# A change to a kernel

A Trainium2 kernel in Tile for eight cores. Each change is traced through the code before it is run; then its result is given, and at the end why.

## The inputs

From the reference program:

~~~python
kernel_name = 'mk_adj_ffn_d1_adj_r2_beff75'
_drawn_inputs = setup_float32
def setup_float32(seed: int=0):
    np.random.seed(seed)
    _w = jnp.asarray
    def _rec_inputs():
        import jax
        import jax.numpy as jnp
        _gk = jax.random.key(0)
        x = -0.0002928 + 1 * jax.random.normal(jax.random.fold_in(_gk, 1), (4096, 256), jnp.float32)
        _a = jax.random.bernoulli(jax.random.fold_in(_gk, 2), 0.000488281, (4096, 4096))
        _a = jnp.logical_or(_a, jnp.swapaxes(_a, -1, -2))
        _a = jnp.logical_or(_a, jnp.eye(4096, dtype=bool))
        _af = _a.astype(jnp.float32)
        _af = _af * jax.random.uniform(jax.random.fold_in(_gk, 3), (4096, 4096), jnp.float32, 0.05, 5.41998)
        adj = _af
        return (x, adj)
    x, adj = _rec_inputs()
    def _L0_gnn_setup():
        import jax, jax.numpy as jnp
        import numpy as np
        N = 4096
        D = 256
        EPS = 1e-12
        key = jax.random.key(0)
        k1, k2 = jax.random.split(key)
        cur = jax.random.normal(k1, (N, D), dtype=jnp.float32)
        incidence_m = jax.random.normal(k2, (N, N), dtype=jnp.float32)
        return {'cur': cur, 'incidence_m': incidence_m}
    _L0_gnn_all = _L0_gnn_setup()
    _L0_gnn_in = {k: v for k, v in _L0_gnn_all.items() if k in ()}
    del _L0_gnn_all
    def _L0_ffn_setup():
        import jax, jax.numpy as jnp
        import numpy as np
        MAX_THRESHOLD = 0.25
        B, S, D, E = (8, 2048, 256, 8)
        key = jax.random.key(0)
        ks = jax.random.split(key, 5)
        scale = 1.0 / np.sqrt(D)
        return {'inputs': jax.random.normal(ks[0], (B, S, D), dtype=jnp.float32), 'W_gate': jax.random.normal(ks[1], (D, E), dtype=jnp.float32) * scale, 'b_gate': jnp.zeros((E,), dtype=jnp.float32), 'W_thr': jax.random.normal(ks[2], (D, 1), dtype=jnp.float32) * scale, 'b_thr': jnp.zeros((1,), dtype=jnp.float32), 'W_exp': jax.random.normal(ks[3], (E, D, D), dtype=jnp.float32) * scale, 'b_exp': jnp.zeros((E, D), dtype=jnp.float32)}
    _L0_ffn_all = _L0_ffn_setup()
    _L0_ffn_in = {k: v for k, v in _L0_ffn_all.items() if k in ('W_gate', 'b_gate', 'W_thr', 'b_thr', 'W_exp', 'b_exp')}
    del _L0_ffn_all
    return {'x': x, 'adj': adj, 'L0_ffn_W_gate': _L0_ffn_in['W_gate'], 'L0_ffn_b_gate': _L0_ffn_in['b_gate'], 'L0_ffn_W_thr': _L0_ffn_in['W_thr'], 'L0_ffn_b_thr': _L0_ffn_in['b_thr'], 'L0_ffn_W_exp': _L0_ffn_in['W_exp'], 'L0_ffn_b_exp': _L0_ffn_in['b_exp']}
def setup_float32(seed=0):
    import zlib
    import numpy as np
    out = dict(_drawn_inputs(seed))
    spreads = {'L0_ffn_b_gate': (0.0, 0.1), 'L0_ffn_b_exp': (0.0, 0.1)}
    factors = {}
    for name, (base, spread) in spreads.items():
        noise = np.random.default_rng([zlib.crc32(name.encode()), seed]).standard_normal(out[name].shape)
        drawn = base * np.exp(spread * noise) if base else spread * noise
        out[name] = jnp.asarray(drawn.astype(out[name].dtype))
    for name, factor in factors.items():
        out[name] = (out[name] * factor).astype(out[name].dtype)
    return out
def setup_inputs():
    return {k: jnp.asarray(v).astype(jnp.bfloat16) for k, v in setup_float32(0).items()}
~~~

## The kernel

This version passes the check below.

~~~python
from concourse import bass, mybir
from concourse.masks import make_identity
BF = mybir.dt.bfloat16
F32 = mybir.dt.float32
A = mybir.AluOpType
AF = mybir.ActivationFunctionType
AX = mybir.AxisListType
ET = mybir.EngineType
GROUP = [list(range(8))]
P, N, D, E = 128, 4096, 256, 8
T = 4
NB = N // P
YW = 258
H = N // 2
SPLIT = 2
WARM = 32
PARTS = 4
def input_shard_spec():
    rows = (("core_a", "core_b", "hbm"), None)
    return {"x": rows, "adj": rows}
def run(*lists):
    for i in range(max(len(l) for l in lists)):
        for l in lists:
            if i < len(l):
                l[i]()
class Net:
    def __init__(self, tc, ins, outs, pools):
        self.tc, self.nc, self.ins, self.out = tc, tc.nc, ins, outs[0]
        self.cp, self.ap, self.mp, self.tp, self.wp, self.pp = pools
        self.adjs, self.mks, self.hs, self.ats, self.accs = {}, {}, {}, {}, {}
        self.x1s, self.zs, self.zts, self.exs, self.gs, self.us, self.rws, self.oms = {}, {}, {}, {}, {}, {}, {}, {}
        self.nparts, self.pts, self.r2s, self.t2s = {}, {}, {}, {}
        self.prs, self.prevs, self.cs, self.dgs, self.uts, self.xbs, self.pss, self.sms, self.dus, self.ubs = {}, {}, {}, {}, {}, {}, {}, {}, {}, {}
    def alloc_adj(self):
        self.adjs = {k: [self.ap.tile([P, H], BF, name=f"adj{k}_{h}") for h in range(2)] for k in range(T)}
    def load_adj(self, k, h, lo=0, hi=H):
        self.nc.sync.dma_start(out=self.adjs[k][h][:, lo:hi], in_=self.ins["adj"][k * P:(k + 1) * P, h * H + lo:h * H + hi])
    def load_weights(self, eng):
        cp, ins = self.cp, self.ins
        self.wg = cp.tile([P, 2, E + 1], BF, name="wg")
        eng.dma_start(out=self.wg[:, :, 0:E], in_=ins["L0_ffn_W_gate"].rearrange("(k p) e -> p k e", p=P))
        eng.dma_start(out=self.wg[:, :, E:E + 1], in_=ins["L0_ffn_W_thr"].rearrange("(k p) e -> p k e", p=P))
        self.bg = cp.tile([1, E + 1], BF, name="bg")
        eng.dma_start(out=self.bg[:, 0:E], in_=ins["L0_ffn_b_gate"].rearrange("(o e) -> o e", o=1))
        eng.dma_start(out=self.bg[:, E:E + 1], in_=ins["L0_ffn_b_thr"].rearrange("(o e) -> o e", o=1))
        self.be = cp.tile([E, D], BF, name="be")
        eng.dma_start(out=self.be[:], in_=ins["L0_ffn_b_exp"][:, :])
        self.wx = cp.tile([P, 2, E, D], BF, name="wx")
        for k in range(2):
            eng.dma_start(out=self.wx[:, k], in_=ins["L0_ffn_W_exp"][:, k * P:(k + 1) * P, :].rearrange("e p f -> p e f"))
    def consts(self):
        nc, cp = self.nc, self.cp
        self.ident = cp.tile([P, P], BF, name="ident")
        make_identity(nc, self.ident[:])
        self.ones = cp.tile([1, P], BF, name="ones")
        nc.vector.memset(self.ones[:], 1.0)
        self.mhalf = cp.tile([P, T], F32, name="mhalf")
        nc.vector.memset(self.mhalf[:], -0.5)
        self.mone = cp.tile([P, 1], F32, name="mone")
        nc.vector.memset(self.mone[:], -1.0)
        self.eighth = cp.tile([P, 1], F32, name="eighth")
        nc.vector.memset(self.eighth[:], 0.125)
        self.warm = cp.tile([P, 1], F32, name="warm")
        nc.vector.memset(self.warm[:], 0.0)
        nc.scalar.activation(self.warm[:], self.warm[:], AF.Exp)
        self.ym = cp.tile([P, T, YW], BF, name="ym")
        nc.vector.memset(self.ym[:, :, D:YW], 1.0)
    def stats(self, xs):
        nc, cp = self.nc, self.cp
        self.xs = xs
        self.st = cp.tile([P, T, 6], F32, name="st")
        self.mv = cp.tile([P, T, 2], F32, name="mv")
        self.ve = cp.tile([P, T], F32, name="ve")
        self.rs = cp.tile([P, T], F32, name="rs")
        for t in range(T):
            nc.vector.bn_stats(self.st[:, t], xs[:, t])
    def moments(self):
        nc = self.nc
        for t in range(T):
            nc.vector.bn_aggr(self.mv[:, t], self.st[:, t])
        nc.vector.tensor_scalar(self.ve[:], self.mv[:, :, 1], 1e-5, None, A.add)
        nc.gpsimd.tensor_tensor(self.rs[:], self.ve[:], self.mhalf[:], A.pow)
    def norm_act(self, ts):
        nc = self.nc
        nb = self.cp.tile([P, T], F32, name="nb")
        nc.vector.scalar_tensor_tensor(nb[:], self.mv[:, :, 0], -1.0, self.rs[:], A.mult, A.mult)
        for t in ts:
            nc.scalar.activation(self.ym[:, t, 0:D], self.xs[:, t], AF.Identity, scale=self.rs[:, t:t + 1], bias=nb[:, t:t + 1])
    def norm(self, t):
        self.nc.vector.tensor_scalar(self.ym[:, t, 0:D], self.xs[:, t], self.mv[:, t, 0:1], self.rs[:, t:t + 1], A.subtract, A.mult)
    def warm_pe(self, n):
        pw = self.pp.tile([P, P], F32, name="pw", tag="pp")
        for _ in range(n):
            self.nc.tensor.matmul(pw[:], lhsT=self.ident[:], rhs=self.ident[:], start=True, stop=True)
    def count_part(self, k, h, lo=0, hi=H):
        if k not in self.cs:
            self.cs[k] = self.wp.tile([P, 4], F32, name="cs"), []
            self.mks[k] = [self.mp.tile([P, H], BF, name=f"mk{i}") for i in range(2)]
        cs, parts = self.cs[k]
        i = self.nparts[k] = self.nparts.get(k, -1) + 1
        parts.append(cs[:, i:i + 1])
        self.nc.vector.tensor_scalar(self.mks[k][h][:, lo:hi], self.adjs[k][h][:, lo:hi], 0.0, 0.0, A.is_gt, A.add, accum_out=parts[-1])
    def count_act(self, k, h, lo, hi):
        if k not in self.cs:
            self.cs[k] = self.wp.tile([P, 4], F32, name="cs"), []
            self.mks[k] = [self.mp.tile([P, H], BF, name=f"mk{i}") for i in range(2)]
        self.acount = self.wp.tile([P, 1], F32, name="ca")
        drop = self.cp.tile([P, hi - lo], BF, name="drop")
        m = self.mks[k][h][:, lo:hi]
        self.nc.vector.tensor_scalar(m, self.adjs[k][h][:, lo:hi], 0.0, None, A.is_gt)
        self.nc.scalar.activation(drop[:], m, AF.Copy, accum_out=self.acount[:])
    def count_half(self, k, h):
        self.count_part(k, h)
    def partial_degree(self, k):
        cs, parts = self.cs[k]
        self.nc.vector.tensor_scalar(cs[:, 3:4], parts[0], parts[1], self.acount[:], A.add, A.add)
        self.cs[k] = cs, [cs[:, 3:4], parts[2]]
    def degree(self, k):
        nc, wp = self.nc, self.wp
        parts = self.cs[k][1]
        cc = wp.tile([P, 1], F32, name="cc")
        nc.vector.tensor_scalar(cc[:], parts[0], parts[-1], 1e-24, A.add, A.max)
        hh = wp.tile([P, 1], F32, name="hh")
        nc.gpsimd.tensor_tensor(hh[:], cc[:], self.mhalf[:, 0:1], A.pow)
        self.hs[k] = hh
    def diag(self, k):
        dg = self.wp.tile([P, P], BF, name="dg")
        self.nc.vector.tensor_scalar(dg[:], self.ident[:], self.hs[k][:], None, A.mult)
        self.dgs[k] = dg
    def inc_ops(self, k, h, lo=0, hi=NB // 2):
        nc = self.nc
        m, a = (t[k][h][:, lo * P:hi * P] for t in (self.mks, self.adjs))
        return [
            lambda: nc.vector.tensor_scalar(m, a, 0.0, self.hs[k][:], A.is_gt, A.mult),
            lambda: nc.vector.tensor_tensor(a, a, m, A.add),
        ]
    def inc_act(self, k, h):
        nc = self.nc
        m, a = self.mks[k][h], self.adjs[k][h]
        nc.scalar.activation(m[:], m[:], AF.Copy, scale=self.hs[k][:])
        return lambda: nc.vector.tensor_tensor(a[:], a[:], m[:], A.add)
    def inc(self, *a):
        run(self.inc_ops(*a))
    def first_adj(self, h):
        nc = self.nc
        for t in range(T):
            self.pts[t, h] = pt = self.pp.tile([P, 4, P], F32, name="pt", tag="pp")
            for j in range(4):
                c = slice((4 * j + t) * P, (4 * j + t + 1) * P)
                nc.tensor.matmul(pt[:, j], lhsT=self.adjs[0][h][:, c], rhs=self.ident[:], start=j == 0, stop=False)
    def first_mask(self, t):
        nc = self.nc
        at = self.ats.setdefault(0, {})
        at[t] = self.tp.tile([P, 8, P], BF, name=f"at{t}")
        for h in range(2):
            pt = self.pts[t, h]
            for j in range(4):
                c = slice((4 * j + t) * P, (4 * j + t + 1) * P)
                nc.tensor.matmul(pt[:, j], lhsT=self.mks[0][h][:, c], rhs=self.dgs[0][:], start=False, stop=j == 3)
            nc.scalar.copy(at[t][:, 4 * h:4 * h + 4], pt[:])
    def first_main(self, t):
        nc = self.nc
        if t == 0:
            self.accs[0] = self.pp.tile([P, D + 1], F32, name="acc", tag="pp")
        for r in range(8):
            nc.tensor.matmul(self.accs[0][:], lhsT=self.ats[0][t][:, r], rhs=self.yas[t][:, r, 0:D + 1], start=t == 0 and r == 0, stop=t == T - 1 and r == 7)
    def flip_raw(self, k, q):
        nc = self.nc
        at = self.ats.setdefault(k, {})
        pt = self.pp.tile([P, 8, P], BF, name="ptb", tag="pp")
        for j in range(8):
            b = q * 8 + j
            c = slice((b % 16) * P, (b % 16 + 1) * P)
            nc.tensor.transpose(pt[:, j], self.adjs[k][b // 16][:, c], self.ident[:])
        at[q] = self.tp.tile([P, 8, P], BF, name=f"at{q}")
        return lambda: nc.scalar.copy(at[q][:], pt[:])
    def flip(self, k, qs):
        for q in qs:
            self.flip_raw(k, q)()
    def main(self, k, bs):
        nc = self.nc
        if 0 in bs:
            self.accs[k] = self.pp.tile([P, D + 1], F32, name="acc", tag="pp")
        acc = self.accs[k]
        for b in bs:
            nc.tensor.matmul(acc[:], lhsT=self.ats[k][b // 8][:, b % 8], rhs=self.yas[b % T][:, b // T, 0:D + 1], start=b == 0, stop=b == NB - 1)
    def gate_bias(self):
        pb = self.pp.tile([P, E + 1], F32, name="pb", tag="pp")
        self.nc.tensor.matmul(pb[:], lhsT=self.ones[:], rhs=self.bg[:], start=True, stop=True)
        self.bgb = self.cp.tile([P, E + 1], F32, name="bgb")
        self.nc.scalar.copy(self.bgb[:], pb[:])
    def resid_ops(self, k):
        nc, wp = self.nc, self.wp
        acc = self.accs[k]
        f = lambda name, w=1: wp.tile([P, w], F32, name=name)
        rd, x1, sx, sq, ss, v2, r2 = f("rd"), f("x1", D), f("sx"), f("sq", D), f("ss"), f("v2"), f("r2")
        z = wp.tile([P, D], BF, name="z")
        self.x1s[k], self.zs[k], self.r2s[k] = x1, z, r2
        def spread():
            nc.vector.tensor_scalar(v2[:], ss[:], 1.0 / D, 1e-5 * D * D, A.mult, A.add)
            nc.gpsimd.tensor_tensor(r2[:], v2[:], self.mhalf[:, 0:1], A.pow)
        return [
            lambda: nc.vector.reciprocal(rd[:], acc[:, D:D + 1]),
            lambda: nc.vector.scalar_tensor_tensor(x1[:], acc[:, 0:D], rd[:], self.xs[:, k], A.mult, A.add, accum_out=sx[:]),
            lambda: (
                nc.vector.tensor_scalar(z[:], x1[:], float(D), sx[:], A.mult, A.subtract),
                nc.scalar.activation(sq[:], x1[:], AF.Square, scale=-float(D), bias=sx[:], accum_out=ss[:]),
            ),
            spread,
        ]
    def center_x(self, k):
        self.xc = self.cp.tile([P, D], F32, name="xc")
        self.nc.vector.tensor_scalar(self.xc[:], self.xs[:, k], self.mv[:, k, 0:1], None, A.subtract)
    def center_ops(self, k):
        nc, wp = self.nc, self.wp
        acc = self.accs[k]
        f = lambda name, w=1: wp.tile([P, w], F32, name=name)
        rd, x1, sq, ss, v2, r2 = f("rd"), f("x1", D), f("sq", D), f("ss"), f("v2"), f("r2")
        z = wp.tile([P, D], BF, name="z")
        self.x1s[k], self.zs[k], self.r2s[k] = x1, z, r2
        def spread():
            nc.vector.tensor_scalar(v2[:], ss[:], 1e-5, None, A.add)
            nc.gpsimd.tensor_tensor(r2[:], v2[:], self.mhalf[:, 0:1], A.pow)
        return [
            lambda: nc.vector.reciprocal(rd[:], acc[:, D:D + 1]),
            lambda: nc.vector.scalar_tensor_tensor(z[:], acc[:, 0:D], rd[:], self.xc[:], A.mult, A.add),
            lambda: nc.vector.scalar_tensor_tensor(sq[:], z[:], 1.0 / D, z[:], A.mult, A.mult, accum_out=ss[:]),
            spread,
            lambda: nc.vector.scalar_tensor_tensor(x1[:], acc[:, 0:D], rd[:], self.xs[:, k], A.mult, A.add),
        ]
    def inverse(self, k):
        self.ri = self.wp.tile([P, 1], F32, name="ri")
        self.nc.vector.reciprocal(self.ri[:], self.r2s[k][:])
    def zflip(self, k):
        nc = self.nc
        pz = self.pp.tile([P, 2, P], BF, name="pz", tag="pp")
        for c in range(2):
            nc.tensor.transpose(pz[:, c], self.zs[k][:, c * P:(c + 1) * P], self.ident[:])
        zt = self.wp.tile([P, 2, P], BF, name="zt")
        nc.scalar.copy(zt[:], pz[:])
        self.zts[k] = zt
    def gate(self, k):
        nc = self.nc
        zt = self.zts[k]
        pg = self.pp.tile([P, E + 1], F32, name="pg", tag="pp")
        for c in range(2):
            nc.tensor.matmul(pg[:], lhsT=zt[:, c], rhs=self.wg[:, c], start=c == 0, stop=c == 1)
        self.gs[k] = pg
    def experts(self, k, qs):
        nc = self.nc
        zt = self.zts[k]
        ex = self.exs.setdefault(k, {})
        for q in qs:
            o = self.pp.tile([P, 2, D], F32, name="ex", tag="pp")
            of = o[:].rearrange("p e f -> p (e f)")
            for c in range(2):
                nc.tensor.matmul(of, lhsT=zt[:, c], rhs=self.wx[:, c, 2 * q:2 * q + 2].rearrange("p e f -> p (e f)"), start=c == 0, stop=c == 1)
            ex[q] = o
    def softmax(self, k):
        nc, wp = self.nc, self.wp
        pg = self.gs[k]
        nm = wp.tile([P, 1], F32, name="nm")
        nc.vector.tensor_reduce(nm[:], pg[:, 0:E], axis=AX.X, op=A.max, negate=True)
        th, t2 = (wp.tile([P, 1], F32, name=i) for i in ("th", "t2"))
        nc.scalar.activation(th[:], pg[:, E:E + 1], AF.Tanh, scale=0.5)
        self.t2s[k] = [lambda: nc.vector.tensor_scalar(t2[:], th[:], 1.0, 0.125, A.add, A.mult)]
        if k == 2:
            self.t2s[k] = []
            nc.scalar.activation(t2[:], th[:], AF.Identity, scale=0.125, bias=self.eighth[:])
        ep = wp.tile([P, E], F32, name="ep")
        sm = wp.tile([P, 1], F32, name="sm")
        nc.scalar.activation(ep[:], pg[:, 0:E], AF.Exp, bias=nm[:], accum_out=sm[:])
        self.sms[k] = t2, ep, sm
    def logits(self, k):
        lg = self.wp.tile([P, E + 1], F32, name="lg")
        self.nc.vector.scalar_tensor_tensor(lg[:], self.gs[k][:], self.r2s[k][:], self.bgb[:], A.mult, A.add)
        self.gs[k] = lg
    def relu_ops(self, k):
        nc, wp = self.nc, self.wp
        t2, ep, sm = self.sms[k]
        f = lambda name, w=1: wp.tile([P, w], F32, name=name)
        t3, u = f("t3"), f("u", E)
        self.us[k] = u
        return self.t2s[k] + [
            lambda: nc.vector.tensor_scalar(t3[:], t2[:], sm[:], None, A.mult),
            lambda: nc.vector.tensor_scalar(u[:], ep[:], t3[:], 0.0, A.subtract, A.max),
        ]
    def sum_ops(self, k):
        nc, wp = self.nc, self.wp
        u = self.us[k]
        f = lambda name, w=1: wp.tile([P, w], F32, name=name)
        ws, w1, rw = f("ws"), f("w1"), f("rw")
        self.rws[k] = rw
        return [
            lambda: nc.vector.reduce_sum(ws[:], u[:], axis=AX.X),
            lambda: nc.vector.scalar_tensor_tensor(w1[:], ws[:], 0.0, ws[:], A.is_equal, A.add),
            lambda: nc.vector.reciprocal(rw[:], w1[:]),
        ]
    def weight_ops(self, k):
        nc, wp = self.nc, self.wp
        head = self.relu_ops(k) + self.sum_ops(k)
        u, rw = self.us[k], self.rws[k]
        un = wp.tile([P, E], F32, name="un")
        ub = wp.tile([P, E], BF, name="ub")
        self.us[k], self.ubs[k] = un, ub
        return head + [
            lambda: nc.vector.tensor_scalar(un[:], u[:], rw[:], self.r2s[k][:], A.mult, A.mult),
            lambda: nc.vector.tensor_scalar(ub[:], u[:], rw[:], None, A.mult),
        ]
    def round_weights(self, k):
        self.ubs[k] = self.wp.tile([P, E], BF, name="ub")
        self.nc.gpsimd.tensor_scalar(self.ubs[k][:], self.us[k][:], self.ri[:], None, A.mult)
    def weights_flip(self, k, eng=None):
        nc, wp = self.nc, self.wp
        ub = self.ubs[k]
        pu = self.pp.tile([E, P], BF, name="pu", tag="pp")
        nc.tensor.transpose(pu[:], ub[:], self.ident[:])
        ut = wp.tile([E, P], BF, name="ut")
        if eng is None:
            nc.scalar.copy(ut[:], pu[:])
        else:
            eng.tensor_copy(ut[:], pu[:])
        self.uts[k] = ut
    def products(self, k, es=range(SPLIT, E), dve=()):
        nc, un, ex = self.nc, self.us[k], self.exs[k]
        if k not in self.prs:
            self.prs[k] = self.wp.tile([P, E, D], BF, name="pr")
        pr = self.prs[k]
        for e in es:
            if e in dve:
                nc.vector.tensor_scalar(pr[:, e], ex[e // 2][:, e % 2], un[:, e:e + 1], None, A.mult)
            else:
                nc.scalar.activation(pr[:, e], ex[e // 2][:, e % 2], AF.Copy, scale=un[:, e:e + 1])
    def out_scale(self, k):
        g = self.nc.gpsimd
        f = lambda name: self.wp.tile([P, 1], F32, name=name)
        ws, w1, rw, self.rr = f("pws"), f("pw1"), f("prw"), f("rr")
        u = self.us[k]
        self.nc.vector.reduce_sum(ws[:], u[:], axis=AX.X)
        g.tensor_scalar(w1[:], ws[:], 0.0, ws[:], A.is_equal, A.add)
        g.tensor_tensor(rw[:], w1[:], self.mone[:], A.pow)
        g.tensor_tensor(self.rr[:], rw[:], self.r2s[k][:], A.mult)
    def pair_product(self, k, e):
        if k not in self.prs:
            self.prs[k] = self.wp.tile([P, E, D], BF, name="pr")
        w = self.us[k][:, e:e + 2].unsqueeze(2).broadcast_to([P, 2, D])
        self.nc.vector.tensor_tensor(self.prs[k][:, e:e + 2], self.exs[k][e // 2][:], w, A.mult)
    def pair_ops(self, k, e):
        nc, u, o = self.nc, self.us[k], self.exs[k][e // 2]
        if k not in self.prs:
            self.prs[k] = self.wp.tile([P, E, D], BF, name="pr")
        h = self.wp.tile([P, D], F32, name="cmb")
        return [
            lambda: nc.vector.tensor_scalar(h[:], o[:, 0], u[:, e:e + 1], None, A.mult),
            lambda: nc.vector.scalar_tensor_tensor(self.prs[k][:, e], o[:, 1], u[:, e + 1:e + 2], h[:], A.mult, A.add),
        ]
    def finish_scaled(self, k):
        om = self.wp.tile([P, D], BF, name="om")
        self.nc.vector.scalar_tensor_tensor(om[:], self.pss[k][:], self.rr[:], self.x1s[k][:], A.mult, A.add)
        self.oms[k] = om
    def chain(self, k, es=range(SPLIT)):
        nc, wp = self.nc, self.wp
        prev = self.prevs.get(k, self.x1s[k])
        for e in es:
            nx = wp.tile([P, D], F32, name="cmb")
            nc.vector.scalar_tensor_tensor(nx[:], self.exs[k][e // 2][:, e % 2], self.us[k][:, e:e + 1], prev[:], A.mult, A.add)
            prev = nx
        self.prevs[k] = prev
    def total(self, k, es, late=2):
        es = list(es)
        es.insert(len(es) - late, None)
        self.total_part(k, es, True, True)
    def total_part(self, k, es, first, last):
        nc = self.nc
        if first:
            self.pss[k] = self.pp.tile([P, D], F32, name="ps", tag="pp")
        for i, e in enumerate(es):
            l, r = (self.uts[k], self.be[:]) if e is None else (self.ident, self.prs[k][:, e])
            nc.tensor.matmul(self.pss[k][:], lhsT=l[:], rhs=r, start=first and i == 0, stop=last and i == len(es) - 1)
    def finish(self, k):
        om = self.wp.tile([P, D], BF, name="om")
        self.nc.vector.tensor_tensor(om[:], self.pss[k][:], self.prevs[k][:], A.add)
        self.oms[k] = om
def kernel(tc, ins, outs):
    nc = tc.nc
    pool = lambda n, b, **kw: tc.tile_pool(name=n, bufs=b, **kw)
    PS = dict(space=bass.MemoryType.PSUM)
    with (
        pool("const", 1) as cp, pool("adjp", 1) as ap, pool("mkp", 2) as mp, pool("tp", 2) as tp, pool("work", 3) as wp,
        pool("pp", 8, **PS) as pp,
        nc.allow_non_contiguous_dma(reason="small weights"),
        tc.manual_schedule(),
    ):
        n = Net(tc, ins, outs, (cp, ap, mp, tp, wp, pp))
        xs = cp.tile([P, T, D], BF, name="xs")
        n.yas = yas = [cp.tile([P, 8, YW], BF, name=f"ya{t}") for t in range(T)]
        oa = [cp.tile([P, 8, D], BF, name=f"oa{k}") for k in range(T)]
        nc.sync.dma_start(out=xs[:], in_=ins["x"][:, :].rearrange("(t p) d -> p t d", p=P))
        with tc.collective(replica_groups=GROUP, shared_outs=[y[:] for y in yas], sems=T) as cc:
            n.alloc_adj()
            n.load_adj(0, 0)
            n.load_adj(0, 1, 0, H // 2)
            n.load_adj(0, 1, H // 2, H)
            n.load_adj(1, 0)
            n.load_adj(1, 1)
            n.consts()
            n.warm_pe(WARM)
            n.stats(xs)
            n.moments()
            n.first_adj(0)
            n.first_adj(1)
            n.count_act(0, 0, 0, H // 2)
            n.count_part(0, 0, H // 2, H)
            n.count_part(0, 1, 0, H // 2)
            n.norm_act(range(T))
            n.count_part(0, 1, H // 2, H)
            def gather(t):
                inc = cc.remote_dma_broadcast_einops(yas[t][:], n.ym[:, t], remote_sem=cc.sems[t], repeat="R p f -> S p R f")
                cc.wait_inc(cc.sems[t], inc, acquire=[yas[t][:]])
            gather(0)
            n.partial_degree(0)
            n.degree(0)
            n.diag(0)
            gather(1)
            gather(2)
            gather(3)
        n.count_half(1, 0)
        nc.vector.memset(n.adjs[2][0][:, 0:1], 0.0)
        n.load_adj(2, 0)
        n.load_adj(2, 1)
        n.load_weights(nc.sync)
        n.load_adj(3, 0)
        n.load_adj(3, 1)
        qs = [range(i * 8, i * 8 + 8) for i in range(4)]
        n.count_half(1, 1)
        n.degree(1)
        for t in range(T):
            n.first_mask(t)
        for i in range(4):
            n.inc(1, i // 2, i % 2 * 8, i % 2 * 8 + 8)
        n.first_main(0)
        n.first_main(1)
        n.flip(1, (0,))
        n.first_main(2)
        n.flip(1, (1,))
        n.first_main(3)
        r0 = n.resid_ops(0)
        run(r0[:3])
        n.flip(1, (2,))
        last = n.flip_raw(1, 3)
        n.count_half(2, 0)
        run(r0[3:])
        n.count_half(2, 1)
        n.degree(2)
        n.center_x(3)
        n.main(1, qs[0])
        n.zflip(0)
        last()
        n.main(1, qs[1])
        n.gate_bias()
        n.gate(0)
        n.main(1, qs[2])
        n.main(1, qs[3])
        n.logits(0)
        add = n.inc_act(2, 1)
        n.softmax(0)
        n.inc(2, 0)
        add()
        n.experts(0, range(4))
        n.flip(2, (0,))
        w, r = n.weight_ops(0), n.resid_ops(1)
        run(w, r[:3])
        n.flip(2, (1, 2))
        last = n.flip_raw(2, 3)
        n.main(2, qs[0])
        n.zflip(1)
        last()
        n.weights_flip(0)
        n.chain(0, (0,))
        run(r[3:])
        n.chain(0, (1,))
        n.products(0, range(2, 8))
        n.count_half(3, 0)
        n.main(2, qs[1])
        n.gate(1)
        n.count_half(3, 1)
        n.degree(3)
        n.main(2, qs[2])
        n.logits(1)
        n.softmax(1)
        n.inc(3, 0)
        add = n.inc_act(3, 1)
        n.main(2, qs[3])
        n.total(0, range(SPLIT, E))
        n.experts(1, range(4))
        w, r = n.weight_ops(1), n.resid_ops(2)
        run(w[:4], r[:2])
        n.flip(3, (0,))
        run(r[2:3])
        add()
        n.finish(0)
        run(w[4:])
        with tc.collective(replica_groups=GROUP, shared_outs=[o[:] for o in oa], sems=2 + 2 * PARTS) as co:
            def send(k, sem, lo=0, hi=P, eng=nc.sync):
                i = co.remote_dma_broadcast_einops(oa[k][lo:hi], n.oms[k][lo:hi], remote_sem=co.sems[sem], repeat="R p f -> S p R f")
                return lambda: store(k, sem, i, lo, hi, eng)
            def store(k, sem, i, lo, hi, eng):
                co.wait_inc(co.sems[sem], i, acquire=[oa[k][lo:hi]])
                eng.dma_start(out=outs[0][:, :].rearrange("(r t p) d -> t p r d", t=T, p=P)[k, lo:hi], in_=oa[k][lo:hi])
            def send_parts(k, sem):
                w = P // PARTS
                for st in [send(k, sem + i, i * w, i * w + w) for i in range(PARTS)]:
                    st()
            send(0, 0)()
            mid = n.flip_raw(3, 1)
            last = n.flip_raw(3, 2)
            mid()
            mid = last
            last = n.flip_raw(3, 3)
            n.chain(1, (0, 1))
            run(r[3:])
            n.chain(1, (2, 3, 4, 5))
            n.products(1, range(6, 8))
            n.main(3, qs[0])
            n.weights_flip(1)
            n.zflip(2)
            mid()
            n.main(3, qs[1])
            n.gate(2)
            n.logits(2)
            n.softmax(2)
            last()
            n.total(1, range(6, E))
            n.finish(1)
            send(1, 1)()
            n.main(3, qs[2])
            run(n.weight_ops(2))
            n.experts(2, range(3))
            n.products(2, (4, 5))
            a, b = n.pair_ops(2, 2), [lambda: n.chain(2, (0,)), lambda: n.chain(2, (1,))]
            run(b, a)
            n.main(3, qs[3])
            n.experts(2, (3,))
            n.products(2, (6,))
            n.weights_flip(2)
            run(n.center_ops(3))
            n.total_part(2, (2,), True, False)
            n.zflip(3)
            n.total_part(2, (4, 5, None), False, False)
            n.gate(3)
            n.products(2, (7,))
            n.logits(3)
            n.softmax(3)
            n.experts(3, (0,))
            n.total_part(2, (6, 7), False, True)
            run(n.t2s[3])
            n.t2s[3] = []
            n.finish(2)
            n.experts(3, (1, 2, 3))
            send_parts(2, 2)
            run(n.relu_ops(3))
            n.inverse(3)
            n.round_weights(3)
            a = n.pair_ops(3, 0)
            a[0]()
            n.out_scale(3)
            a[1]()
            n.pair_product(3, 4)
            n.products(3, (2, 3))
            n.weights_flip(3)
            n.products(3, (6, 7))
            n.total(3, (2, 3, 0, 6, 4, 5, 7), late=4)
            n.finish_scaled(3)
            send_parts(3, 2 + PARTS)
~~~

## The check

Each version is built for the chip and then run in the instruction-level simulator with its race detector on. The run must end, and the outputs must be finite and agree with the reference within bounds. A version can fail by a data race, a semaphore race, a deadlock, NaN or inf, wrong values, a read of memory that it has not written, or a refusal by the build. The simulator fills memory that was never written with NaN and refuses most reads of bytes that still belong to an earlier tile. Tile gives a tile its slot at its first write; tiles of one tag take their slots in the order in which the code first writes them, while other ready work may be reordered; a deadlock over slots is found when the kernel is built.

## Change 1, to the kernel above

~~~diff
--- before.py
+++ after.py
@@ -29,7 +29,7 @@
         self.cp, self.ap, self.mp, self.tp, self.wp, self.pp = pools
         self.adjs, self.mks, self.hs, self.ats, self.accs = {}, {}, {}, {}, {}
         self.x1s, self.zs, self.zts, self.exs, self.gs, self.us, self.rws, self.oms = {}, {}, {}, {}, {}, {}, {}, {}
-        self.nparts, self.pts, self.r2s, self.t2s = {}, {}, {}, {}
+        self.nparts, self.pts, self.r2s, self.t2s, self.lows = {}, {}, {}, {}, {}
         self.prs, self.prevs, self.cs, self.dgs, self.uts, self.xbs, self.pss, self.sms, self.dus, self.ubs = {}, {}, {}, {}, {}, {}, {}, {}, {}, {}
     def alloc_adj(self):
         self.adjs = {k: [self.ap.tile([P, H], BF, name=f"adj{k}_{h}") for h in range(2)] for k in range(T)}
@@ -70,7 +70,6 @@
         self.xs = xs
         self.st = cp.tile([P, T, 6], F32, name="st")
         self.mv = cp.tile([P, T, 2], F32, name="mv")
-        self.ve = cp.tile([P, T], F32, name="ve")
         self.rs = cp.tile([P, T], F32, name="rs")
         for t in range(T):
             nc.vector.bn_stats(self.st[:, t], xs[:, t])
@@ -78,14 +77,15 @@
         nc = self.nc
         for t in range(T):
             nc.vector.bn_aggr(self.mv[:, t], self.st[:, t])
-        nc.vector.tensor_scalar(self.ve[:], self.mv[:, :, 1], 1e-5, None, A.add)
-        nc.gpsimd.tensor_tensor(self.rs[:], self.ve[:], self.mhalf[:], A.pow)
+        self.mn = self.cp.tile([P, T], F32, name="mn")
+        nc.gpsimd.scalar_tensor_tensor(self.rs[:], self.mv[:, :, 1], 1e-5, self.mhalf[:], A.add, A.pow)
+        nc.vector.tensor_scalar(self.mn[:], self.mv[:, :, 0], -1.0, None, A.mult)
+        self.nb = self.cp.tile([P, T], F32, name="nb")
+        nc.gpsimd.tensor_tensor(self.nb[:], self.mn[:], self.rs[:], A.mult)
     def norm_act(self, ts):
         nc = self.nc
-        nb = self.cp.tile([P, T], F32, name="nb")
-        nc.vector.scalar_tensor_tensor(nb[:], self.mv[:, :, 0], -1.0, self.rs[:], A.mult, A.mult)
         for t in ts:
-            nc.scalar.activation(self.ym[:, t, 0:D], self.xs[:, t], AF.Identity, scale=self.rs[:, t:t + 1], bias=nb[:, t:t + 1])
+            nc.scalar.activation(self.ym[:, t, 0:D], self.xs[:, t], AF.Identity, scale=self.rs[:, t:t + 1], bias=self.nb[:, t:t + 1])
     def norm(self, t):
         self.nc.vector.tensor_scalar(self.ym[:, t, 0:D], self.xs[:, t], self.mv[:, t, 0:1], self.rs[:, t:t + 1], A.subtract, A.mult)
     def warm_pe(self, n):
@@ -113,15 +113,18 @@
         self.count_part(k, h)
     def partial_degree(self, k):
         cs, parts = self.cs[k]
-        self.nc.vector.tensor_scalar(cs[:, 3:4], parts[0], parts[1], self.acount[:], A.add, A.add)
-        self.cs[k] = cs, [cs[:, 3:4], parts[2]]
+        g = self.nc.gpsimd
+        g.tensor_scalar(cs[:, 3:4], self.acount[:], 1e-24, parts[0], A.max, A.add)
+        low = self.wp.tile([P, 1], F32, name="low")
+        g.tensor_scalar(low[:], cs[:, 3:4], parts[1], None, A.add)
+        self.lows[k] = low
     def degree(self, k):
-        nc, wp = self.nc, self.wp
-        parts = self.cs[k][1]
-        cc = wp.tile([P, 1], F32, name="cc")
-        nc.vector.tensor_scalar(cc[:], parts[0], parts[-1], 1e-24, A.add, A.max)
+        g, wp, parts = self.nc.gpsimd, self.wp, self.cs[k][1]
+        if k not in self.lows:
+            self.lows[k] = wp.tile([P, 1], F32, name="low")
+            g.tensor_scalar(self.lows[k][:], parts[0], 1e-24, None, A.max)
         hh = wp.tile([P, 1], F32, name="hh")
-        nc.gpsimd.tensor_tensor(hh[:], cc[:], self.mhalf[:, 0:1], A.pow)
+        g.scalar_tensor_tensor(hh[:], parts[-1], self.lows[k][:], self.mhalf[:, 0:1], A.add, A.pow)
         self.hs[k] = hh
     def diag(self, k):
         dg = self.wp.tile([P, P], BF, name="dg")
@@ -215,12 +218,11 @@
         nc, wp = self.nc, self.wp
         acc = self.accs[k]
         f = lambda name, w=1: wp.tile([P, w], F32, name=name)
-        rd, x1, sq, ss, v2, r2 = f("rd"), f("x1", D), f("sq", D), f("ss"), f("v2"), f("r2")
+        rd, x1, sq, ss, r2 = f("rd"), f("x1", D), f("sq", D), f("ss"), f("r2")
         z = wp.tile([P, D], BF, name="z")
         self.x1s[k], self.zs[k], self.r2s[k] = x1, z, r2
         def spread():
-            nc.vector.tensor_scalar(v2[:], ss[:], 1e-5, None, A.add)
-            nc.gpsimd.tensor_tensor(r2[:], v2[:], self.mhalf[:, 0:1], A.pow)
+            nc.gpsimd.scalar_tensor_tensor(r2[:], ss[:], 1e-5, self.mhalf[:, 0:1], A.add, A.pow)
         return [
             lambda: nc.vector.reciprocal(rd[:], acc[:, D:D + 1]),
             lambda: nc.vector.scalar_tensor_tensor(z[:], acc[:, 0:D], rd[:], self.xc[:], A.mult, A.add),
~~~

### Trace

1. The diff, hunk by hunk.
 - `__init__`: adds the dict `self.lows`. The left side has five names and the right side five dicts.
 - `stats`: drops tile `ve` ([P, T] F32, const pool).
 - `moments`: adds const tiles `mn` and `nb`. `rs` comes from one gpsimd `scalar_tensor_tensor`, `mn` from VectorE, `nb` from a gpsimd multiply.
 - `norm_act`: drops the local `nb` and its VectorE op; ScalarE reads `self.nb`.
 - `partial_degree`: two gpsimd `tensor_scalar` ops write `cs[:, 3:4]` and the work tile `low`; the rewrite of `self.cs[k]` goes.
 - `degree`: tag `cc` goes; tag `low` enters for k not in `lows`; `hh` comes from a gpsimd `scalar_tensor_tensor`.
 - `center_ops`: drops `v2`; `r2` comes from one gpsimd op.
 No PSUM tile, explicit semaphore or DMA is touched.

2. Formula of `rs`. Does `scalar_tensor_tensor(self.rs[:], self.mv[:, :, 1], 1e-5, self.mhalf[:], A.add, A.pow)` keep the operand order? The kernel's own form `scalar_tensor_tensor(x1[:], acc[:, 0:D], rd[:], self.xs[:, k], A.mult, A.add)` means (in0 op0 scalar) op1 in1. The result is (var + 1e-5) ** -0.5, the old value. Shapes are [P, 4] for `rs`, the `mv` column and `mhalf`. `mhalf` is memset in `consts()`, which runs before `moments()`. `mv[:, t]` is written for t = 0, 1, 2, 3 by `bn_aggr` before the read. Bytes and values agree.

3. Formula of `nb`. Old: (mean * -1) * rs. New: `mn` = mean * -1, then `nb` = mn * rs. Negation is exact, so the product is the same. Is `nb` written before its reader? `n.moments()` comes before `n.norm_act(range(T))`, and the reader uses `self.nb[:, t:t + 1]` for t = 0 to 3, within [P, T]. The writer is gpsimd and the reader ScalarE; `mn` goes VectorE to gpsimd, `rs` gpsimd to gpsimd.

4. The gpsimd to gpsimd edge. The Trainium skill (GPSIMD Engine Reference) warns that consecutive Pool instructions are no barrier between different Q7 cores. `rs` to `nb` is read by the same partitions it was written on, so core k reads only what core k wrote; besides, these are pool tiles, whose read-after-write Tile records and turns into waits. The same holds for `cs[:, 3:4]` to `low` to `hh`. No unordered access arises.

5. `partial_degree(0)`. Which indices exist? `count_act(0, 0, 0, H // 2)` creates `cs` and an empty list and writes `acount`. The three `count_part` calls give i = 0, 1, 2, so `parts` holds columns 0, 1, 2. Column 3 of the [P, 4] tile is free for `cs[:, 3:4]`. New first op: max(acount, 1e-24) + parts[0]. Second: plus parts[1]. The `low` tile then covers quarters 0, 1 and 2.

6. Now `self.cs[0]` is not rewritten. Does `degree(0)` pick a wrong part? It takes `parts = self.cs[k][1]`, still the three-entry list, and `parts[-1]` is column 2, the last quarter. Since 0 is in `self.lows`, the branch is skipped. `hh` = (parts[2] + low) ** -0.5. Every quarter is added exactly once: acount for columns 0 to H/2, parts[0] for H/2 to H, parts[1] and parts[2] for the second half.

7. `degree(k)` for k = 1, 2, 3. `count_half` twice gives parts[0], parts[1]. Here `low` = max(parts[0], 1e-24), and `hh` = (parts[1] + low) ** -0.5. Does moving the clamp matter? A first half with zero entries gives 1e-24 plus the other count. Counts are integers up to 4096, and each row has its diagonal entry of at least about 0.05, so the total is at least 1 and 1e-24 vanishes in fp32. If the first half is empty the sum is 1e-24 + parts[1], which is parts[1]. No base of zero reaches `pow`, hence no inf.

8. Slots of tag `low`. Four tiles (k = 0 to 3) share three slots. `low0` is last read by `hh` of `degree(0)`. `low3` is first written in `degree(3)`, far behind, and it waits only on that earlier Pool read. No cycle. For `cs`, tile 3 takes the slot of tile 0 at `n.count_half(3, 0)`; tile 0's last reader is `hh0`, as the old final `cs` reader was `cc0`. `ca` has one tile. `hh` has the same four tiles, with `hs[0]` last read in `diag(0)`.

9. Tag `v2`. `resid_ops` still allocates it for k = 0, 1, 2, exactly three slots; `center_ops(3)` no longer needs a fourth. Its unpacking has five names, `rd, x1, sq, ss, r2`, against five calls. `spread` closes over `ss` and `r2`. `ss` is produced by the third op and `spread` is fourth, so the read has a writer. `(ss + 1e-5) ** -0.5` equals the old pair. `inverse(3)`, `logits(3)` and `out_scale(3)` read `r2s[3]` after it.

10. Queue blocking. Between `gather(0)` and `gather(1)` Pool now runs three degree ops rather than one. What do they wait for? `acount` from ScalarE and three columns from VectorE. ScalarE's count activation reads the mask slice that VectorE writes right before it, and it stands ahead of `norm_act` in program order. VectorE's counts need adjacency DMAs and no gather. The old `hh` op already stood at that place and transitively needed the same four counts, so no new cross-core wait appears. `norm_act` waits on `nb`, which Pool finishes from `moments()` operands alone. Neither loops back. Where `wait_inc` itself executes is not printed; none of the changed operands in `moments`, `partial_degree` and `degree` depends on a received row.

11. Legality on gpsimd. PSUM is forbidden to it: `mv`, `mhalf`, `rs`, `mn`, `nb`, `acount`, `cs`, `low`, `hh`, `ss`, `r2` all sit in SBUF pools. The Pool already runs `tensor_scalar` with a pointer scalar and `tensor_tensor` with `A.pow`. New is `scalar_tensor_tensor` on this engine, with one immediate scalar and once a [P, 1] F32 pointer scalar, `lows[k]`. The Trainium skill does not say whether gpsimd takes that form with `pow`. Two tensors plus one scalar, all fp32 and starting at partition 0, break no printed operand rule. This point stays open rather than closed.

12. Removed readers. `self.ve` and `cc` have no other use. `norm()` reads `mv` and `rs`, both still made. VectorE's quadrant rule concerns inputs with different start quadrants, and every new input starts at partition 0. In space, `mn` replaces `ve` and `low` replaces `cc`, so the sum does not grow.

13. Weighing. Arithmetic, indices, slots and order all close. The riskiest new access is the Pool chain `acount`/`cs` to `low` to `hh`; for the data it is closed by `parts[-1]` being column 2 and by tile-tracked dependencies. The remaining doubt is a refusal of the gpsimd `scalar_tensor_tensor` with `pow`, for which no line gives evidence. The forecast is a pass, with a build refusal as the runner-up.

Verdict before the run: it passes the check (chance of passing: 80 in 100).

### Result

The version was refused by the build.

~~~text
ValueError: I-203: Engine Pool is invalid for TensorScalarPtr instruction. Must be DVE. A scalar_tensor_tensor runs only on the Vector engine (DVE), and the compiler refuses the program. Use nc.vector.scalar_tensor_tensor
~~~

## Trying a fix

The message names engine Pool on a TensorScalarPtr instruction: `scalar_tensor_tensor` is built only for the Vector engine. Step 11 left exactly this open. The change brings in three such calls on Pool: `rs` in `moments`, `hh` in `degree`, and `r2` in `center_ops`. The build meets `moments()` first, since `n.moments()` precedes every `degree` and `center_ops` call, so the `rs` line is likely the one refused; the other two carry the same slip. A repair can supply the same add followed by the same power in forms that Pool already runs here: `tensor_scalar`, as in `round_weights`, and `tensor_tensor` with `A.pow`. Moving the calls to `nc.vector` would put the power on an engine where no printed line runs it and undo the move to Pool, so each call is split on Pool.

~~~diff
--- before.py
+++ after.py
@@ -79,5 +79,7 @@
             nc.vector.bn_aggr(self.mv[:, t], self.st[:, t])
         self.mn = self.cp.tile([P, T], F32, name="mn")
-        nc.gpsimd.scalar_tensor_tensor(self.rs[:], self.mv[:, :, 1], 1e-5, self.mhalf[:], A.add, A.pow)
+        self.ve = self.cp.tile([P, T], F32, name="ve")
+        nc.gpsimd.tensor_scalar(self.ve[:], self.mv[:, :, 1], 1e-5, None, A.add)
+        nc.gpsimd.tensor_tensor(self.rs[:], self.ve[:], self.mhalf[:], A.pow)
         nc.vector.tensor_scalar(self.mn[:], self.mv[:, :, 0], -1.0, None, A.mult)
         self.nb = self.cp.tile([P, T], F32, name="nb")
@@ -125,5 +127,7 @@
             g.tensor_scalar(self.lows[k][:], parts[0], 1e-24, None, A.max)
         hh = wp.tile([P, 1], F32, name="hh")
-        g.scalar_tensor_tensor(hh[:], parts[-1], self.lows[k][:], self.mhalf[:, 0:1], A.add, A.pow)
+        cc = wp.tile([P, 1], F32, name="cc")
+        g.tensor_scalar(cc[:], parts[-1], self.lows[k][:], None, A.add)
+        g.tensor_tensor(hh[:], cc[:], self.mhalf[:, 0:1], A.pow)
         self.hs[k] = hh
     def diag(self, k):
@@ -219,9 +223,10 @@
         acc = self.accs[k]
         f = lambda name, w=1: wp.tile([P, w], F32, name=name)
-        rd, x1, sq, ss, r2 = f("rd"), f("x1", D), f("sq", D), f("ss"), f("r2")
+        rd, x1, sq, ss, v2, r2 = f("rd"), f("x1", D), f("sq", D), f("ss"), f("v2"), f("r2")
         z = wp.tile([P, D], BF, name="z")
         self.x1s[k], self.zs[k], self.r2s[k] = x1, z, r2
         def spread():
-            nc.gpsimd.scalar_tensor_tensor(r2[:], ss[:], 1e-5, self.mhalf[:, 0:1], A.add, A.pow)
+            nc.gpsimd.tensor_scalar(v2[:], ss[:], 1e-5, None, A.add)
+            nc.gpsimd.tensor_tensor(r2[:], v2[:], self.mhalf[:, 0:1], A.pow)
         return [
             lambda: nc.vector.reciprocal(rd[:], acc[:, D:D + 1]),
~~~

No Pool `scalar_tensor_tensor` remains, and the sums and powers keep their values. The tiles `ve`, `cc` and `v2` return at the sizes of the passing kernel; only `mn` and tag `low` come on top, a few bytes per partition. Tags `cc` and `v2` again have four tiles on three slots, released by early Pool reads. The remaining risk is another refusal that the first one hid, such as `A.max` in a Pool `tensor_scalar`; it weighs little. Chance of passing: 90 in 100.

The patched version passed the check.

The run confirms that the build takes the add and the power on Pool as two instructions, and that the outputs and the race check hold; the patched version was not run on a chip. The patch cures the fault at all three places, though no run tested one alone. It gives up only the fusing of sum and power into one instruction. No other Pool `scalar_tensor_tensor` is printed.

## Why change 1 failed

The deciding rule comes from the build's message: the instruction form itself belongs to one engine, whatever its operands, dtypes and memories. In the kernel before the change every `scalar_tensor_tensor` was on `nc.vector`. Where a sum came before a power, the two were separate instructions, and the arithmetic placed on Pool used only `tensor_scalar` and `tensor_tensor`.

On a chip. The build refuses this version, so no program exists and nothing reaches a chip.

The trace in hindsight. Step 11 saw that `scalar_tensor_tensor` was new on gpsimd, wrote that two tensors plus one scalar "break no printed operand rule" and left the point open; step 13 then counted it as a small doubt. Absence of a printed rule was taken as near permission. The printed code gave a hint: in `moments`, `degree` and both `spread` functions the sum before the power was a `nc.vector.tensor_scalar` and the power a `nc.gpsimd.tensor_tensor`, and `out_scale` used two Pool instructions for its sum and power. That hint is no proof; the firm rule comes from the message.

Step 13 said that no line gave evidence of a refusal, which overlooks that pattern. The steps on formulas, indices, slots and order are not what the build refused, and the patched version, which keeps the formulas and the move to Pool, passed.

To carry over. When a change moves an operation to another engine, check the exact instruction form against what that engine accepts, not only its memories and dtypes: a `scalar_tensor_tensor` is refused on Pool, while the kernel's `tensor_scalar` and `tensor_tensor` are built there.
